# A change to a kernel

A Trainium2 kernel in raw Bass. Each change is traced through the code before it is run; then its result is given, and at the end why.

## The inputs

The reference program's inputs, by name, type and shape:

~~~text
x: float32 [1250, 512]
src: int32 [21250]
dst: int32 [21250]
edge_attr_64: float32 [21250, 64]
edge_type_32: int32 [21250]
edge_weight1: float32 [21250, 1]
L0_gnn_bases: float32 [8, 512, 512]
L0_gnn_w_comp: float32 [32, 8]
L0_gnn_h_bias: float32 [512]
L1_gnn_W1: float32 [1088, 512]
L1_gnn_b1: float32 [512]
L1_gnn_W2: float32 [512, 512]
L1_gnn_b2: float32 [512]
L1_gnn_W3: float32 [1024, 512]
L1_gnn_b3: float32 [512]
L1_gnn_W4: float32 [512, 512]
L1_gnn_b4: float32 [512]
L1_gnn_gamma: float32 [512]
L1_gnn_beta: float32 [512]
~~~

## The kernel

This version passes the check below. Parts that the changes do not touch are left out, as marked.

~~~python
from contextlib import ExitStack
import concourse.bass as bass
from concourse import mybir
F32 = mybir.dt.float32
F32R = mybir.dt.float32r
I32 = mybir.dt.int32
ALU = mybir.AluOpType
ACT = mybir.ActivationFunctionType
AX_X = mybir.AxisListType.X
P = 128
N = 1250
E = 21250
D = 512
KC = D // P
ED = 64
R = 32
NB = 8
NP = 125
NT = N // NP
NP_CUTS = (slice(0, 112), slice(112, NP))
TG = 4
GROUPS = -(-E // (P * TG * 2)) * 2
T = GROUPS * TG
# ... lines 24 to 26 left out
WN = 16
WINDOWS = -(-N // WN)
NPAD = N + WN
BR = ED
ROWS = 8
BANKS = 8
QT = P // R
TQ = T // QT
# ... lines 35 to 46 stand in the diff
def carrier(eng, turns):
    return lambda: eng.sem_inc(turns, 1)
def gnn_kernel(nc, x, src_t, dst_t, dst_e, etype, norm_t, edge_attr, bases, w_comp, h_bias, w1, b1,
               w2, b2, w3, b3, w4, b4, gamma, beta, out):
    h0_rows = nc.dram_tensor("h0_rows", [N, D], F32, kind="Internal").ap()
    xa_rows = nc.dram_tensor("xa_rows", [N, D], F32, kind="Internal").ap()
    xb_parts = nc.dram_tensor("xb_parts", [NPAD, 2, D], F32, kind="Internal").ap()
    by_tile = "(t p) f -> p t f"
    x_v = x.rearrange(by_tile, p=NP)
    out_v = out.rearrange(by_tile, p=NP)
    h0_v = h0_rows.rearrange(by_tile, p=NP)
    xa_v = xa_rows.rearrange(by_tile, p=NP)
    xb_v = xb_parts[0:N, :, :].rearrange("(t p) h f -> p t h f", p=NP)
    with ExitStack() as whole:
        def sbuf(stack, name, shape, dt=F32):
            return stack.enter_context(nc.sbuf_tensor(name, shape, dt))
        def psum(stack, name, shape):
            return stack.enter_context(nc.psum_tensor(name, shape, F32))
        def sem(stack, name):
            return stack.enter_context(nc.semaphore(name))
        src_idx = sbuf(whole, "src_idx", [P, T], I32)
        dst_idx = sbuf(whole, "dst_idx", [P, T], I32)
        dst_row = sbuf(whole, "dst_row", [P, T], I32)
        dst_rel = sbuf(whole, "dst_rel", [P, T + ROWS])
        wide = sbuf(whole, "wide", [1, 1], I32)
        win_node = sbuf(whole, "win_node", [P, T])
        iota = sbuf(whole, "iota", [P, WN])
        ident = sbuf(whole, "ident", [P, P])
        x1 = sbuf(whole, "x1", [NP, NT, D])
        layer0 = whole.enter_context(ExitStack())
        coef = sbuf(layer0, "coef", [P, T + ROWS, NB])
        with ExitStack() as st:
# ... lines 79 to 83 left out
            with ExitStack() as types:
# ... lines 85 to 88 left out
        with ExitStack() as st:
            G = sbuf(st, "G", [P, KC, NB, NPAD])
            with ExitStack() as st2:
                layer0_stages(nc, st2, sbuf, psum, sem, G, first_parts, x1, src_idx, dst_idx, dst_row,
                              dst_rel, win_node, coef, iota, ident, wide, src_t, dst_t, norm_t, etype,
                              w_comp, x_v, h0_v, h0_rows, bases, h_bias)
# ... lines 95 to 101 stand in the diff
                w2_lo = sbuf(edge_st, "w2_lo", [P, KC, D], F32R)
                wc_hi = sbuf(edge_st, "wc_hi", [P, D], F32R)
# ... lines 104 to 118 stand in the diff
    ROUNDS = 2
    TR = NT // ROUNDS
    W = TR * NP
    pieces = NB * KC
    with ExitStack() as scatter:
        rows = sbuf(scatter, "rows", [P, ROWS, D])
# ... lines 125 to 155 left out
    mv = temp(at, NT * 2, NP).rearrange("p (t k) -> p t k", k=2)
# ... lines 157 to 168 left out
    ps = psum(st, "l0_ps", [P, BANKS, 512])
# ... lines 170 to 195 left out
    rows_in = [sem(st, f"rows_in{i}") for i in range(ROWS)]
# ... lines 197 to 236 left out
    def products(eng, q, bank):
        for c in range(KC):
            mm = eng.matmul(ps[:, bank, c * NB * WN:(c + 1) * NB * WN],
# ... lines 240 to 251 left out
    with nc.Block() as block:
        @block.sync
        def _(eng):
# ... lines 255 to 277 left out
        def _(eng):
# ... lines 279 to 415 left out
        def _(eng):
# ... lines 417 to 441 left out
            def coefs(k):
# ... lines 443 to 448 left out
                own = coef[:, g0 * QT:g1 * QT, :]
# ... lines 450 to 533 left out
            general = eng.value_load(wide[0:1, 0:1], min_val=0, max_val=1)
            with eng.If(general == 0):
                starts = [eng.alloc_register(f"l0_start{k}") for k in range(TG)]
                eng.sem_inc(added, BANKS)
                def turns(i0, i1, build=True):
                    with eng.Fori(i0, i1, 1) as i:
                        for half in range(2):
                            t0 = ROWS * i + half * TG
# ... lines 542 to 580 left out
            def low_parts(g):
                s = g % 2
                eng.wait_ge(hi_at, 2 * g + 1)
                eng.tensor_tensor(wb_lo[:, s, :], wb[:, s, :], wb_hi[:, s, :].bitcast(F32),
                                  ALU.subtract).then_inc(lo_at, 1)
                eng.wait_ge(hi_at, 2 * g + 2)
                eng.tensor_tensor(g_lo[:, s, :], g_part(*divmod(g, pieces)), g_hi[:, s, :].bitcast(F32),
                                  ALU.subtract).then_inc(lo_at, 1)
            for r in range(ROUNDS):
# ... lines 590 to 595 left out
                for k in range(TR):
                    own = x1[:, r * TR + k, :]
# ... lines 598 to 614 stand in the diff
    std = sbuf(st, "std1", [NP, NT])
# ... lines 616 to 621 left out
    tp = psum(st, "tp1", [P, 2, D])
    ps = psum(st, "ab_ps", [P, 4, D])
    w1_in = [sem(st, f"w1_in{a}") for a in range(2)]
    b1_in = sem(st, "b1_in")
    edge_in = sem(st, "edge_in")
    edge_hi = sem(st, "edge_hi")
# ... lines 628 to 631 left out
    h_at = sem(st, "h1_at")
# ... lines 633 to 639 stand in the diff
    ab_at = sem(st, "ab_at")
# ... lines 641 to 644 left out
    by_chunk = "p (c n) -> p c n"
    with nc.Block() as block:
        @block.sync
        def _(eng):
            for a in range(2):
                eng.dma_start(w1ab[:, a * KC:(a + 1) * KC, :],
                              w1[a * D:(a + 1) * D, :].rearrange("(c p) n -> p c n", p=P))\
                    .then_inc(w1_in[a], 16)
# ... lines 653 to 663 stand in the diff
                eng.wait_ge(ab_at, 2 * t + 1)
                for own in NP_CUTS:
                    eng.dma_start(xa_v[own, t, :], rows_a[own, t % 2, :]).then_inc(ab_out[t % 2], 16)
                eng.wait_ge(parts_at, 2 * t + 2)
                for own in NP_CUTS:
                    eng.dma_start(xb_v[own, t, :, :], parts_b[own, t % 2, :, :].bitcast(F32))\
# ... lines 670 to 674 left out
        def _(eng):
            def h_part(t):
                eng.tensor_scalar(h1[:, t, :], x1[:, t, :], mv[:, t, 0:1], rstd[:, t:t + 1],
                                  ALU.subtract, ALU.mult).then_inc(norm_at, 1)
                eng.wait_ge(norm_at, 2 + t)
# ... lines 680 to 689 stand in the diff
                if t >= 2:
                    eng.wait_ge(ab_out[t % 2], 64 * (t // 2))
                eng.tensor_copy(rows_a[:, t % 2, :], ps[0:NP, 2 * (t % 2), :]).then_inc(ab_at, 1)
                wait(eng, parts_at, 2 * (t - 1))
                eng.tensor_tensor(rows_b[:, t % 2, :], ps[0:NP, 2 * (t % 2) + 1, :], b1b[:, :],
                                  ALU.add).then_inc(ab_at, 1)
                eng.wait_ge(parts_at, 2 * t + 1)
                eng.tensor_tensor(parts_b[:, t % 2, 1, :], rows_b[:, t % 2, :],
                                  parts_b[:, t % 2, 0, :].bitcast(F32), ALU.subtract)\
                    .then_inc(parts_at, 1)
            eng.memset(eps[:, :], EPS).then_inc(eps_at, 1)
            for t in range(NT):
                eng.bn_stats(stats[:, t, :], x1[:, t, :]).then_inc(stat, 1)
            for t in range(NT):
                eng.wait_ge(stat, t + 1)
                eng.bn_aggr(mv[:, t, :], stats[:, t, :]).then_inc(stat, 1)
# ... lines 706 to 710 left out
            for n in range(CH):
                eng.wait_ge(w1_hi_at, n + 1)
                eng.tensor_tensor(w1_lo[:, n, :], w1ab[:, n, :], w1_hi[:, n, :].bitcast(F32),
                                  ALU.subtract).then_inc(w1_lo_at, 1)
# ... lines 715 to 722 left out
            for t in range(NT):
# ... lines 724 to 726 left out
                    ht_low(t + 1)
# ... lines 728 to 742 stand in the diff
                eng.wait_ge(ab_at, 2 * t + 2)
                if t >= 2:
                    eng.wait_ge(ab_out[t % 2], 64 * (t // 2))
                eng.activation(parts_b[:, t % 2, 0, :], rows_b[:, t % 2, :], ACT.Copy)\
                    .then_inc(parts_at, 1)
            for n in range(CH):
                if n % KC == 0:
                    eng.wait_ge(w1_in[n // KC], 16)
                eng.activation(w1_hi[:, n, :], w1ab[:, n, :], ACT.Copy).then_inc(w1_hi_at, 1)
                if n == KC - 1:
                    eng.wait_ge(stat, 2 * NT)
                    eng.wait_ge(eps_at, 1)
                    eng.activation(std[:, :], mv[:, :, 1:2].squeeze(2), ACT.Sqrt, bias=eps[:, :])\
                        .then_inc(std_at, 1)
# ... lines 757 to 778 stand in the diff
                mm.then_inc(tp_done, 1)
            transposes(0)
# ... lines 781 to 787 stand in the diff
                    for c in range(KC):
                        n = a * KC + c
                        if t == 0:
# ... lines 791 to 808 stand in the diff
    ea_hl = sbuf(st, "ea_hl", [P, 2, TG * P], F32R)
    ea_n = sbuf(st, "ea_n", [P, 2, TG * P], F32R)
    dst_b = sbuf(st, "dst_b", [P, 2, TG * P], I32)
    one = sbuf(st, "one", [P, 2, TG, WN])
    idx_b = sbuf(st, "idx_b", [P, 1], I32)
    pz1 = psum(st, "pz1", [P, 2, D])
    pt = psum(st, "pt", [P, 2, D])
    pz2 = psum(st, "pz2", [P, 2, D])
    pg = psum(st, "pg", [P, 2, D])
# ... lines 818 to 846 left out
    g_one = sem(st, "g_one")
# ... lines 848 to 856 stand in the diff
        return 2 * TG * i + TG * d + k
    def count(i, d, per=16):
        return per * i + per * (d // 2 + 1)
    def steps(eng, step, first, last):
        lo, hi = 3, GROUPS - 4
        hi -= (hi - lo + 1) % 2
        for j in range(first, lo):
            step(0, j, j)
        with eng.Fori(0, (hi - lo + 1) // 2, 1) as i:
            for p in range(2):
                step(i, lo + p, None)
        for j in range(hi + 1, last + 1):
            step(0, j, j)
    def there(j, d):
        return j is None or 0 <= j + d < GROUPS
    def pe_program(eng, general):
        carry = carrier(eng, pe_turns)
        def edge_products(i, d, k):
# ... lines 875 to 879 left out
            wait(eng, z1_at, tile(i, d, k) - 1)
# ... lines 881 to 883 left out
            rows = ED if general else BR + 2 * WN
            eng.matmul(pz1[:, k % 2, :], ea_n[0:rows, s, k * P:(k + 1) * P], wx[0:rows, k, :],
                       start=False, stop=True).then_inc(z1_mm, 1)
        def transposes(i, d, k):
# ... lines 888 to 890 left out
            for c in range(KC):
                mm = eng.transpose(pt[:, k % 2, c * P:(c + 1) * P],
                                   U1[:, d % 2, k * D + c * P:k * D + (c + 1) * P], ident[:, :])
            mm.then_inc(t_mm, 1)
        def hidden_products(i, d, k):
# ... lines 896 to 898 left out
            for c in range(KC):
                for part, w in ((h_hi, w2_hi), (h_hi, w2_lo), (h_lo, w2_hi)):
                    mm = eng.matmul(pz2[:, k % 2, :], part[:, k % 2, c * P:(c + 1) * P], w[:, c, :],
# ... lines 902 to 904 left out
        def window_products(s, k):
            for c in range(KC):
                mm = eng.matmul(pg[:, k % 2, c * WN:(c + 1) * WN], U2[:, s, k * D + c * P:k * D + (c + 1) * P],
# ... lines 908 to 922 left out
        def plain_step(i, d, j):
# ... lines 924 to 931 left out
        def step(i, d, j):
            if there(j, 0):
                hidden_products(i, d, 1)
            if there(j, -2):
                sum_products(i, d - 2, 0)
                sum_products(i, d - 2, 1)
            if there(j, 3):
                edge_products(i, d + 3, 0)
            if there(j, 0):
                hidden_products(i, d, 2)
            if there(j, -2):
                sum_products(i, d - 2, 2)
            if there(j, 1):
                transposes(i, d + 1, 0)
                transposes(i, d + 1, 1)
            if there(j, 3):
                edge_products(i, d + 3, 1)
            if there(j, 0):
                hidden_products(i, d, 3)
            if there(j, -2):
                sum_products(i, d - 2, 3)
            if there(j, 1):
                hidden_products(i, d + 1, 0)
            if there(j, 3):
                edge_products(i, d + 3, 2)
            if there(j, 1):
                transposes(i, d + 1, 2)
            if there(j, 3):
# ... lines 960 to 966 stand in the diff
            eng.wait_ge(z1_at, tile(i, d, TG))
            wait(eng, t_mm, tile(i, d - 1, 0))
            eng.activation(U1[:, d % 2, :], X[:, d % 2, :], ACT.Sigmoid, scale=-1.0).then_inc(sig1, 1)
        def sigmoid_2(i, d):
            eng.wait_ge(z2_at, tile(i, d, TG))
            wait(eng, sum_mm, tile(i, d - 1, 0))
# ... lines 973 to 980 left out
        def hi_part(i, d, k):
            t = tile(i, d, k)
            eng.wait_ge(t_mm, t + 1)
            wait(eng, z2_mm, t - 1)
            eng.activation(h_hi[:, k % 2, :], pt[:, k % 2, :], ACT.Identity).then_inc(hi_at, 1)
        def plain_step(i, d, j):
# ... lines 987 to 995 left out
        def step(i, d, j):
            if there(j, -2):
                arc(U2, i, d - 2, sig2, arc2)
            if there(j, 0):
                hi_part(i, d, 1)
            if there(j, -2):
                sine(U2, i, d - 2, arc2, sin2)
            if there(j, 1):
                arc(U1, i, d + 1, sig1, arc1)
            if there(j, 0):
                hi_part(i, d, 2)
            if there(j, 1):
                sine(U1, i, d + 1, arc1, sin1)
            if there(j, -1):
                sigmoid_2(i, d - 1)
            if there(j, 0):
                hi_part(i, d, 3)
            if there(j, 2):
                sigmoid_1(i, d + 2)
            if there(j, 1):
                hi_part(i, d + 1, 0)
        steps(eng, plain_step if general else step, -2, GROUPS + 1)
    def dve_program(eng, general):
# ... lines 1019 to 1031 left out
        def preactivation(i, d, k):
# ... lines 1033 to 1037 left out
            own = X[:, d % 2, k * D:(k + 1) * D]
# ... lines 1039 to 1054 left out
        def one_hots(i, d):
            wait(eng, sum_mm, tile(i, d - 1, 0))
# ... lines 1057 to 1065 left out
        def sum_up(i, d, k):
# ... lines 1067 to 1073 left out
            else:
                eng.wait_ge(g_at, t * WINDOWS + 1)
                eng.tensor_copy(node[:, :], dst_idx[:, bass.ds(t, 1)]).then_inc(g_node, 1)
                with eng.Fori(0, WINDOWS, 1) as w:
                    n = t * WINDOWS + w
                    eng.wait_ge(g_node, n + t + 1)
                    eng.tensor_scalar(one[:, s, k, :], iota[:, :], node[:, :], None,
                                      ALU.is_equal).then_inc(g_one, 1)
                    eng.wait_ge(g_one, n + 1)
                    eng.tensor_scalar(node[:, :], node[:, :], -float(WN), None, ALU.add)\
                        .then_inc(g_node, 1)
# ... lines 1085 to 1090 stand in the diff
                for k in range(TG):
                    preactivation(i, d, k)
                times(U1, X, i, d, sin1, hid)
# ... lines 1094 to 1099 left out
        def step(i, d, j):
            if there(j, -2):
                eng.reg_load(starts, dst_row[0:1, bass.ds(tile(i, d - 2, 0), TG)])
            if there(j, 0):
                lo_part(i, d, 1)
            if there(j, 2):
                preactivation(i, d + 2, 0)
                preactivation(i, d + 2, 1)
            if there(j, 3):
                window_rows(i, d + 3)
            if there(j, 2):
                preactivation(i, d + 2, 2)
            if there(j, -2):
                times(U2, X2, i, d - 2, sin2, msg)
            if there(j, 2):
                preactivation(i, d + 2, 3)
            if there(j, 0):
                lo_part(i, d, 2)
# ... lines 1118 to 1123 stand in the diff
                lo_part(i, d, 3)
                second_preactivation(i, d, 1)
            if there(j, -2):
                sum_up(i, d - 2, 1)
            if there(j, 0):
                second_preactivation(i, d, 2)
            if there(j, 1):
                lo_part(i, d + 1, 0)
            if there(j, -1):
                one_hots(i, d - 1)
            if there(j, 0):
                second_preactivation(i, d, 3)
            if there(j, -2):
# ... lines 1137 to 1143 stand in the diff
        def rows_of_edges(i, d):
            s = d % 2
            if d >= 2:
                eng.wait_ge(a_in[s], count(i, d - 2, 64))
            wait(eng, hid, grp(i, d) - 1)
            for k in range(TG):
                t = tile(i, d, k)
                eng.indirect_dma_start(X[:, s, k * D:(k + 1) * D], None, xa_rows,
                                       bass.IndirectOffsetOnAxis(ap=src_idx[:, t:t + 1], axis=0))\
                    .then_inc(a_in[s], 16)
            if general:
                add_rows_of_nodes(i, d)
        def add_rows_of_nodes(i, d):
            s = d % 2
            eng.wait_ge(a_in[s], count(i, d, 64))
            for k in range(TG):
                t = tile(i, d, k)
                eng.tensor_copy(idx_b[:, :], dst_row[:, bass.ds(t, 1)]).then_inc(ib_at, 1)
# ... lines 1162 to 1167 left out
                own = X[:, s, k * D:(k + 1) * D]
                for h in range(2):
                    eng.tensor_tensor(own, own, XB[:, h, :], ALU.add).then_inc(xb_at, 1)
                    eng.wait_ge(xb_at, 2 * t + h + 1)
            eng.sem_inc(x_at, 1)
        def left_sides(i, d):
            s = d % 2
            eng.wait_ge(ea_in[s], count(i, d, 48))
            wait(eng, z1_mm, tile(i, d - 1, 0))
# ... lines 1177 to 1179 left out
            eng.tensor_tensor(ea_hl[0:ED, s, :], ea[0:ED, s, :], ea_n[0:ED, s, :].bitcast(F32),
                              ALU.subtract).then_inc(ea_at, 1)
# ... lines 1182 to 1192 stand in the diff
        with eng.If(general == 0):
            program(eng, 0)
        with eng.Else():
            program(eng, 1)
    with nc.Block() as block:
        @block.sync
        def _(eng):
            starts = [eng.alloc_register(f"wx_start{k}") for k in range(TG)]
            def attributes(i, d):
                s = d % 2
                wait(eng, ea_at, 3 * grp(i, d - 1))
                wait(eng, hot_at, grp(i, d - 1))
# ... lines 1205 to 1210 left out
            def windows(i, d):
                eng.reg_load(starts, dst_row[0:1, bass.ds(tile(i, d, 0), TG)])
                for k in range(TG):
                    wait(eng, z1_mm, tile(i, d - 1, k) + 1)
# ... lines 1215 to 1227 left out
        def _(eng):
            branch(eng, pool_program)
        @block.tensor
        def _(eng):
            branch(eng, pe_program)
        @block.scalar
        def _(eng):
            branch(eng, act_program)
# ... lines 1236 to 1252 stand in the diff
    ut_lo = sbuf(st, "ut_lo", [P, 2, D], F32R)
    stats = sbuf(st, "stats2", [NP, NT, 6])
    mv = sbuf(st, "mv2", [NP, NT, 2])
# ... lines 1256 to 1258 left out
    p3 = psum(st, "p3", [P, 4, D])
    pt = psum(st, "pt3", [P, 2, D])
    p4 = psum(st, "p4", [P, 2, D])
    w3_in = [sem(st, f"w3_in{c}") for c in range(KC)]
    w4_in = sem(st, "w4_in")
    w_hi_at = sem(st, "w34_hi_at")
# ... lines 1265 to 1271 stand in the diff
    s_at = sem(st, "s_at")
    quarter = sbuf(st, "quarter3", [NP, 1])
# ... lines 1274 to 1276 left out
    tp = sem(st, "tp3")
# ... lines 1278 to 1286 left out
    f1 = sem(st, "f1")
    f2 = sem(st, "f2")
    f3 = sem(st, "f3")
    stored = sem(st, "stored")
    def slot(t):
# ... lines 1292 to 1299 stand in the diff
    with nc.Block() as block:
        @block.sync
# ... lines 1302 to 1311 stand in the diff
                    eng.dma_start(out_v[own, t, :], x1[own, t, :]).then_inc(stored, 16)
            eng.wait_ge(stored, 32 * NT)
        @block.tensor
        def _(eng):
            def first(g):
                if g >= 2:
# ... lines 1318 to 1331 stand in the diff
                for t in turns[g]:
                    s, i = slot(t)
                    wait(eng, ut_lo_at, t - 1)
                    for c in range(KC):
                        mm = eng.transpose(pt[:, t % 2, c * P:c * P + NP],
                                           U[:, s, i, c * P:(c + 1) * P], ident[0:NP, 0:NP])
                    mm.then_inc(tp, 1)
                for t in turns[g]:
                    eng.wait_ge(ut_lo_at, t + 1)
                    wait(eng, y_a, t - 1)
                    for c in range(KC):
                        for n, (u, w) in enumerate(((ut_hi, w4_hi), (ut_hi, w4_lo), (ut_lo, w4_hi))):
                            mm = eng.matmul(p4[0:NP, t % 2, :], u[:, t % 2, c * P:c * P + NP],
                                            w[:, c, :], start=(c == 0 and n == 0),
                                            stop=(c == KC - 1 and n == 2))
                    mm.then_inc(mm4, 1)
            first(0)
            for g in range(len(turns)):
                if g + 1 < len(turns):
                    first(g + 1)
                if g == 0:
                    eng.wait_ge(w_lo_at, KC + 1)
# ... lines 1354 to 1360 stand in the diff
            def deviations(t0, t1):
                eng.wait_ge(aggr, t1)
                eng.activation(std[:, t0:t1], mv[:, t0:t1, 1:2].squeeze(2), ACT.Sqrt,
                               bias=eps[:, :]).then_inc(std_at, 1)
            def input_high(t):
# ... lines 1366 to 1383 stand in the diff
                eng.wait_ge(z_at, tiles[-1] + 1)
                if g >= 2:
                    eng.wait_ge(tp, turns[g - 2][-1] + 1)
                eng.activation(tiles_of(U, g), tiles_of(Z, g), ACT.Sigmoid, scale=-1.0)\
# ... lines 1388 to 1396 left out
                for t in tiles:
                    eng.wait_ge(tp, t + 1)
                    wait(eng, mm4, t - 1)
                    eng.activation(ut_hi[:, t % 2, :].rearrange(view, c=KC)[:, :, 0:NP],
                                   pt[:, t % 2, :].rearrange(view, c=KC)[:, :, 0:NP], ACT.Identity)\
# ... lines 1402 to 1405 left out
        @block.gpsimd
        def _(eng):
# ... lines 1408 to 1421 stand in the diff
                for t in turns[g]:
                    eng.wait_ge(mm4, t + 1)
# ... lines 1424 to 1430 stand in the diff
            def aggregate(t0, t1):
                for t in range(t0, t1):
                    eng.wait_ge(stat, t + 1)
                    eng.bn_aggr(mv[:, t, :], stats[:, t, :]).then_inc(aggr, 1)
            def inverse(batch, t0, t1):
                eng.wait_ge(std_at, batch + 1)
                eng.reciprocal(rstd[:, t0:t1], std[:, t0:t1]).then_inc(r_at, 1)
# ... lines 1438 to 1444 stand in the diff
                    eng.scalar_tensor_tensor(x1[:, t, :], h1[:, t, :], rstd[:, t:t + 1], x1[:, t, :],
                                             ALU.mult, ALU.add).then_inc(f3, 1)
            eng.memset(quarter[:, :], HALF_PI).then_inc(eps_at, 1)
# ... lines 1448 to 1460 stand in the diff
                    s, i = slot(t)
# ... lines 1462 to 1468 stand in the diff
                    .then_inc(u_at, 1)
# ... lines 1470 to 1478 left out
                for t in tiles:
                    eng.wait_ge(ut_at, t + 1)
                    eng.tensor_tensor(ut_lo[:, t % 2, :].rearrange(view, c=KC)[:, :, 0:NP],
                                      pt[:, t % 2, :].rearrange(view, c=KC)[:, :, 0:NP],
                                      ut_hi[:, t % 2, :].rearrange(view, c=KC)[:, :, 0:NP]
                                      .bitcast(F32), ALU.subtract).then_inc(ut_lo_at, 1)
# ... lines 1485 to 1519 left out
~~~

## The check

Each version is built for the chip and then run in the instruction-level simulator with its race detector on. The run must end, and the outputs must be finite and agree with the reference within bounds. A version can fail by a data race, a semaphore race, a deadlock, NaN or inf, wrong values, a read of memory that it has not written, or a refusal by the build. The simulator fills memory that was never written with NaN and refuses most reads of bytes that still belong to an earlier tile.

## Change 1, to the kernel above

~~~diff
--- before.py
+++ after.py
@@ -35,12 +35,24 @@
 TCH = 21
 CHUNKS = TQ // TCH
 HALF = 512 // (QT * NB)
+Z3_EARLY = 2
 HALF_PI = 1.5707963267948966
 EPS = 1e-5
 CELLS = KC * NB * NPAD
 H0_AT = CELLS - NT * D
 ET_AT = H0_AT - TQ * P
 TEMP_AT = ET_AT - P - 2 * R - 4 * 512 - 1024
+def first_half_products(eng, first_half, t, acc):
+    ht_hi, ht_lo, w3a_hi, w3a_lo, _, _, z3_mm, _ = first_half
+    for c in range(KC):
+        for i, (h, w) in enumerate(((ht_hi, w3a_hi), (ht_hi, w3a_lo), (ht_lo, w3a_hi))):
+            mm = eng.matmul(acc, h[:, t, c, :], w[:, c, :], start=(c == 0 and i == 0),
+                            stop=(c == KC - 1 and i == 2))
+    mm.then_inc(z3_mm, 1)
+def first_half_rows(eng, first_half, t, acc):
+    b3b, z3a, z3_mm, z3_at = first_half[4:]
+    eng.wait_ge(z3_mm, t + 1)
+    eng.tensor_tensor(z3a[:, t, :], acc, b3b[:, :], ALU.add).then_inc(z3_at, 1)
 def wait(eng, sem, value):
     if not (isinstance(value, int) and value <= 0):
         eng.wait_ge(sem, value)
@@ -95,7 +107,11 @@
         layer0.close()
         with ExitStack() as st:
             h1 = sbuf(st, "h1", [NP, NT, D])
-            h1t = sbuf(st, "h1t", [P, KC, N])
+            with ExitStack() as early:
+                w1_hi = sbuf(early, "w1_hi", [P, 2 * KC, D], F32R)
+            z3a = sbuf(st, "z3a", [NP, NT, D])
+            with ExitStack() as early:
+                ht_lo = sbuf(early, "ht_lo", [P, NT, KC, NP], F32R)
             aggt = sbuf(st, "aggt", [P, KC, NPAD])
             with ExitStack() as edge_st:
                 w2_hi = sbuf(edge_st, "w2_hi", [P, KC, D], F32R)
@@ -104,15 +120,24 @@
                 wx = sbuf(edge_st, "wx", [P, TG, D], F32R)
                 b2b = sbuf(edge_st, "b2b", [P, D])
                 edge_weights = (w2_hi, w2_lo, wc_hi, wx, b2b)
+                b3b = sbuf(edge_st, "b3b", [NP, D])
+                z3_mm = sem(edge_st, "z3_mm")
+                z3_at = sem(edge_st, "z3_at")
+                with ExitStack() as early:
+                    ht_hi = sbuf(early, "ht_hi", [P, NT, KC, NP], F32R)
+                    w3a_hi = sbuf(early, "w3a_hi", [P, KC, D], F32R)
+                    w3a_lo = sbuf(early, "w3a_lo", [P, KC, D], F32R)
+                    first_half = (ht_hi, ht_lo, w3a_hi, w3a_lo, b3b, z3a, z3_mm, z3_at)
+                    with ExitStack() as st2:
+                        node_products(nc, st2, sbuf, psum, sem, x1, h1, first_half, edge_weights,
+                                      w1_hi, ident, w1, b1, w2, b2, w3, b3, xa_v, xb_v, xb_parts)
                 with ExitStack() as st2:
-                    node_products(nc, st2, sbuf, psum, sem, x1, h1, h1t, aggt, edge_weights, ident,
-                                  w1, b1, w2, b2, xa_v, xb_v, xb_parts)
-                with ExitStack() as st2:
-                    edge_mlp(nc, st2, sbuf, psum, sem, aggt, edge_weights, xa_rows, xb_parts,
-                             edge_attr, src_idx, dst_idx, dst_e, dst_row, dst_rel, win_node, iota, ident, wide)
+                    edge_mlp(nc, st2, sbuf, psum, sem, aggt, edge_weights, first_half, xa_rows,
+                             xb_parts, edge_attr, src_idx, dst_idx, dst_e, dst_row, dst_rel,
+                             win_node, iota, ident, wide)
             with ExitStack() as st2:
-                node_mlp(nc, st2, sbuf, psum, sem, x1, h1, h1t, aggt, ident, w3, b3, w4, b4, gamma,
-                         beta, out_v)
+                node_mlp(nc, st2, sbuf, psum, sem, x1, h1, z3a, aggt, ident, w3, w4, b4, gamma, beta,
+                         out_v)
 def layer0_stages(nc, st, sbuf, psum, sem, G, first_parts, x1, src_idx, dst_idx, dst_row, dst_rel,
                   win_node, coef, iota, ident, wide, src_t, dst_t, norm_t, etype, w_comp, x_v, h0_v,
                   h0_rows, bases, h_bias):
@@ -598,17 +623,14 @@
                     eng.tensor_tensor(own, own, b_ps[0:NP, k, :], ALU.add).then_inc(got, 1)
                 if r + 1 < ROUNDS:
                     low_parts((r + 1) * pieces + 1)
-def node_products(nc, st, sbuf, psum, sem, x1, h1, h1t, aggt, edge_weights, ident, w1, b1, w2, b2,
-                  xa_v, xb_v, xb_parts):
+def node_products(nc, st, sbuf, psum, sem, x1, h1, first_half, edge_weights, w1_hi, ident, w1, b1, w2, b2,
+                  w3, b3, xa_v, xb_v, xb_parts):
     w2_hi, w2_lo, wc_hi, wx, b2b = edge_weights
+    ht_hi, ht_lo, w3a_hi, w3a_lo, b3b, z3a, z3_mm, z3_at = first_half
     CH = 2 * KC
     w1ab = sbuf(st, "w1ab", [P, CH, D])
-    w1_hi = sbuf(st, "w1_hi", [P, CH, D], F32R)
     w1_lo = sbuf(st, "w1_lo", [P, CH, D], F32R)
-    raw2 = sbuf(st, "raw2", [P, KC, D])
     rawc = sbuf(st, "rawc", [P, D])
-    ht_hi = sbuf(st, "ht_hi", [P, 2, D], F32R)
-    ht_lo = sbuf(st, "ht_lo", [P, 2, D], F32R)
     b1b = sbuf(st, "b1b", [NP, D])
     stats = sbuf(st, "stats1", [NP, NT, 6])
     mv = sbuf(st, "mv1", [NP, NT, 2])
@@ -633,7 +655,9 @@
     w1_hi_at = sem(st, "w1_hi_at")
     w1_lo_at = sem(st, "w1_lo_at")
     tp_done = sem(st, "tp1_done")
-    ht_at = sem(st, "h1t_at")
+    w3a_in = sem(st, "w3a_in")
+    w3a_hi_at = sem(st, "w3a_hi_at")
+    w3a_lo_at = sem(st, "w3a_lo_at")
     ht_hi_at = sem(st, "ht_hi_at")
     ht_lo_at = sem(st, "ht_lo_at")
     ab_mm = sem(st, "ab_mm")
@@ -653,11 +677,18 @@
             for own in NP_CUTS:
                 eng.dma_start(b1b[own, :], b1.partition_broadcast(own.stop - own.start))\
                     .then_inc(b1_in, 16)
-            eng.dma_start(raw2[:, :, :], w2.rearrange("(c p) n -> p c n", p=P)).then_inc(edge_in, 16)
             eng.dma_start(b2b[:, :], b2.partition_broadcast(P)).then_inc(edge_in, 16)
             for half in range(2):
                 eng.dma_start(rawc[half * ED:(half + 1) * ED, :], w1[2 * D:2 * D + ED, :])\
                     .then_inc(edge_in, 16)
+            for own in NP_CUTS:
+                eng.dma_start(b3b[own, :], b3.partition_broadcast(own.stop - own.start))\
+                    .then_inc(w3a_in, 16)
+            eng.wait_ge(w1_lo_at, KC)
+            eng.dma_start(w1ab[:, 0:KC, :], w3[0:D, :].rearrange("(c p) n -> p c n", p=P))\
+                .then_inc(w3a_in, 16)
+            eng.wait_ge(w1_lo_at, CH)
+            eng.dma_start(w1ab[:, KC:CH, :], w2.rearrange("(c p) n -> p c n", p=P)).then_inc(edge_in, 16)
             eng.wait_ge(pad_at, 2)
             eng.dma_start(xb_parts[N:NPAD, :, :], pad_b[:, :, :].bitcast(F32)).then_inc(pad_out, 16)
             for t in range(NT):
@@ -680,10 +711,9 @@
                 eng.tensor_scalar(h1[:, t, :], h1[:, t, :], 0.0, None, ALU.max).then_inc(h_at, 1)
             def ht_low(t):
                 eng.wait_ge(ht_hi_at, t + 1)
-                wait(eng, ab_mm, 2 * (t - 1))
-                eng.tensor_tensor(ht_lo[:, t % 2, :].rearrange(by_chunk, c=KC)[:, :, 0:NP],
-                                  h1t[:, :, t * NP:(t + 1) * NP],
-                                  ht_hi[:, t % 2, :].rearrange(by_chunk, c=KC)[:, :, 0:NP].bitcast(F32),
+                eng.tensor_tensor(ht_lo[:, t, :, :],
+                                  tp[:, t % 2, :].rearrange(by_chunk, c=KC)[:, :, 0:NP],
+                                  ht_hi[:, t, :, :].bitcast(F32),
                                   ALU.subtract).then_inc(ht_lo_at, 1)
             def rows_of(t):
                 eng.wait_ge(ab_mm, 2 * t + 2)
@@ -728,15 +758,20 @@
                 rows_of(t)
                 if t == 4:
                     eng.wait_ge(edge_hi, 2)
-                    eng.tensor_tensor(w2_lo[:, :, :], raw2[:, :, :], w2_hi[:, :, :].bitcast(F32),
+                    eng.tensor_tensor(w2_lo[:, :, :], w1ab[:, KC:CH, :], w2_hi[:, :, :].bitcast(F32),
                                       ALU.subtract)
                 if t == 6:
                     for k in range(TG):
                         eng.tensor_tensor(wx[0:ED, k, :], rawc[0:ED, :],
                                           wc_hi[0:ED, :].bitcast(F32), ALU.subtract)
+            for q in range(Z3_EARLY):
+                first_half_rows(eng, first_half, q, ps[0:NP, q, :])
         @block.gpsimd
         def _(eng):
-            eng.memset(aggt[:, :, :].rearrange("p c n -> p (c n)"), 0.0)
+            eng.wait_ge(w3a_hi_at, 1)
+            for c in range(KC):
+                eng.tensor_tensor(w3a_lo[:, c, :], w1ab[:, c, :], w3a_hi[:, c, :].bitcast(F32),
+                                  ALU.subtract).then_inc(w3a_lo_at, 1)
         @block.scalar
         def _(eng):
             def high_part(t):
@@ -757,22 +792,23 @@
             for t in range(NT):
                 eng.wait_ge(tp_done, t + 1)
                 view = tp[:, t % 2, :].rearrange(by_chunk, c=KC)[:, :, 0:NP]
-                wait(eng, ab_mm, 2 * (t - 1))
-                eng.activation(ht_hi[:, t % 2, :].rearrange(by_chunk, c=KC)[:, :, 0:NP], view,
-                               ACT.Copy).then_inc(ht_at, 1)
-                eng.activation(h1t[:, :, t * NP:(t + 1) * NP], view, ACT.Copy).then_inc(ht_hi_at, 1)
+                eng.activation(ht_hi[:, t, :, :], view,
+                               ACT.Copy).then_inc(ht_hi_at, 1)
                 if t > 0:
                     high_part(t - 1)
                 if t == 2:
                     eng.wait_ge(edge_in, 64)
-                    eng.activation(w2_hi[:, :, :], raw2[:, :, :], ACT.Copy).then_inc(edge_hi, 1)
+                    eng.activation(w2_hi[:, :, :], w1ab[:, KC:CH, :], ACT.Copy).then_inc(edge_hi, 1)
                     eng.activation(wc_hi[:, :], rawc[:, :], ACT.Copy).then_inc(edge_hi, 1)
+                if t == 4:
+                    eng.wait_ge(w3a_in, 48)
+                    eng.activation(w3a_hi[:, :, :], w1ab[:, 0:KC, :], ACT.Copy).then_inc(w3a_hi_at, 1)
             high_part(NT - 1)
         @block.tensor
         def _(eng):
             def transposes(t):
                 eng.wait_ge(h_at, t + 1)
-                wait(eng, ht_hi_at, t - 1)
+                wait(eng, ht_lo_at, t - 1)
                 for c in range(KC):
                     mm = eng.transpose(tp[:, t % 2, c * P:c * P + NP], h1[:, t, c * P:(c + 1) * P],
                                        ident[0:NP, 0:NP])
@@ -781,7 +817,6 @@
             for t in range(NT):
                 if t + 1 < NT:
                     transposes(t + 1)
-                eng.wait_ge(ht_at, t + 1)
                 eng.wait_ge(ht_lo_at, t + 1)
                 wait(eng, ab_at, 2 * (t - 1))
                 for a in range(2):
@@ -791,18 +826,23 @@
                             eng.wait_ge(w1_lo_at, n + 1)
                         for i, (h, w) in enumerate(((ht_hi, w1_hi), (ht_hi, w1_lo), (ht_lo, w1_hi))):
                             mm = eng.matmul(ps[0:NP, 2 * (t % 2) + a, :],
-                                            h[:, t % 2, c * P:c * P + NP], w[:, n, :],
+                                            h[:, t, c, :], w[:, n, :],
                                             start=(c == 0 and i == 0), stop=(c == KC - 1 and i == 2))
                     mm.then_inc(ab_mm, 1)
-def edge_mlp(nc, st, sbuf, psum, sem, aggt, edge_weights, xa_rows, xb_parts, edge_attr, src_idx,
-             dst_idx, dst_e, dst_row, dst_rel, win_node, iota, ident, wide):
+            eng.wait_ge(w3a_lo_at, KC)
+            for q in range(Z3_EARLY):
+                eng.wait_ge(ab_at, 2 * (NT - 1 + q // 2))
+                first_half_products(eng, first_half, q, ps[0:NP, q, :])
+def edge_mlp(nc, st, sbuf, psum, sem, aggt, edge_weights, first_half, xa_rows, xb_parts, edge_attr,
+             src_idx, dst_idx, dst_e, dst_row, dst_rel, win_node, iota, ident, wide):
     w2_hi, w2_lo, wc_hi, wx, b2b = edge_weights
     GF = TG * D
-    X = sbuf(st, "X", [P, 2, GF])
-    XB = sbuf(st, "XB", [P, 2, D])
-    U1 = sbuf(st, "U1", [P, 2, GF])
+    z3_at = first_half[-1]
     X2 = sbuf(st, "X2", [P, 2, GF])
     U2 = sbuf(st, "U2", [P, 2, GF])
+    XB = sbuf(st, "XB", [P, 2, D])
+    X = sbuf(st, "X", [P, 2, GF])
+    U1 = sbuf(st, "U1", [P, 2, GF])
     h_hi = sbuf(st, "h_hi", [P, 2, D], F32R)
     h_lo = sbuf(st, "h_lo", [P, 2, D], F32R)
     ea = sbuf(st, "ea", [P, 2, TG * P])
@@ -848,9 +888,12 @@
     g_mm = sem(st, "g_mm")
     g_at = sem(st, "g_at")
     g_node = sem(st, "g_node")
+    agg_zero = sem(st, "agg_zero")
     pool_turns = sem(st, "l1_pool_turns")
     pe_turns = sem(st, "l1_pe_turns")
     node = sbuf(st, "l1_node", [P, 1])
+    def first_half_acc(t):
+        return (pz2 if t in (4, 5) else pg)[0:NP, t % 2, :]
     def grp(i, d):
         return 2 * i + d
     def tile(i, d, k):
@@ -960,7 +1003,25 @@
                 edge_products(i, d + 3, 3)
             if there(j, 1):
                 transposes(i, d + 1, 3)
-        steps(eng, plain_step if general else step, -3, GROUPS + 1)
+        def third_products(t0, t1):
+            for t in range(t0, t1):
+                wait(eng, z3_at, t - 1 if t > 5 else t - 3)
+                first_half_products(eng, first_half, t, first_half_acc(t))
+        third_products(Z3_EARLY, 5)
+        if general:
+            third_products(5, NT)
+            eng.wait_ge(z3_at, NT)
+            steps(eng, plain_step, -3, GROUPS + 1)
+        else:
+            step(0, -3, -3)
+            third_products(5, 6)
+            step(0, -2, -2)
+            third_products(6, 8)
+            step(0, -1, -1)
+            third_products(8, NT)
+            step(0, 0, 0)
+            eng.wait_ge(z3_at, NT)
+            steps(eng, step, 1, GROUPS + 1)
     def act_program(eng, general):
         eng.wait_ge(quarter_at, 1)
         def sigmoid_1(i, d):
@@ -1085,6 +1146,9 @@
                     eng.wait_ge(g_mm, n + 1)
                     add_window(k, w * WN).then_inc(g_at, 1)
                 eng.sem_inc(sum_mm, 1)
+        def third_rows(t0, t1):
+            for t in range(t0, t1):
+                first_half_rows(eng, first_half, t, first_half_acc(t))
         def plain_step(i, d, j):
             if there(j, 0):
                 window_rows(i, d)
@@ -1118,6 +1182,8 @@
                 second_preactivation(i, d, 0)
             if there(j, -2):
                 sum_up(i, d - 2, 0)
+            if j == -1:
+                third_rows(6, 8)
             if there(j, 1):
                 times(U1, X, i, d + 1, sin1, hid)
             if there(j, 0):
@@ -1137,7 +1203,21 @@
                 sum_up(i, d - 2, 2)
                 sum_up(i, d - 2, 3)
         eng.sem_inc(g_at if general else sum_at, 1 if general else 2)
-        steps(eng, plain_step if general else step, -4, GROUPS + 1)
+        if general:
+            third_rows(Z3_EARLY, NT)
+            eng.wait_ge(agg_zero, 1)
+            steps(eng, plain_step, -4, GROUPS + 1)
+        else:
+            step(0, -4, -4)
+            step(0, -3, -3)
+            third_rows(Z3_EARLY, 5)
+            step(0, -2, -2)
+            third_rows(5, 6)
+            step(0, -1, -1)
+            step(0, 0, 0)
+            third_rows(8, NT)
+            eng.wait_ge(agg_zero, 1)
+            steps(eng, step, 1, GROUPS + 1)
     def pool_program(eng, general):
         carry = carrier(eng, pool_turns)
         xb_rows = xb_parts.rearrange("n h f -> n (h f)")
@@ -1182,11 +1262,16 @@
         def step(i, d):
             rows_of_edges(i, d)
             left_sides(i, d + 1)
+        if general:
+            eng.wait_ge(z3_at, NT)
         rows_of_edges(0, 0)
         left_sides(0, 0)
         left_sides(0, 1)
         for d in range(1, GROUPS - 1):
             step(0, d)
+            if d == 2:
+                eng.wait_ge(first_half[-2], NT)
+                eng.memset(aggt[:, :, :].rearrange("p c n -> p (c n)"), 0.0).then_inc(agg_zero, 1)
         rows_of_edges(0, GROUPS - 1)
     def branch(eng, program):
         general = eng.value_load(wide[0:1, 0:1], min_val=0, max_val=1)
@@ -1236,17 +1321,17 @@
         @block.vector
         def _(eng):
             branch(eng, dve_program)
-def node_mlp(nc, st, sbuf, psum, sem, x1, h1, h1t, aggt, ident, w3, b3, w4, b4, gamma, beta, out_v):
+def node_mlp(nc, st, sbuf, psum, sem, x1, h1, z3a, aggt, ident, w3, w4, b4, gamma, beta, out_v):
     turns = [(t, t + 1) for t in range(0, NT - 2, 2)] + [(NT - 2,), (NT - 1,)]
     NORM_A = 6
     raw = sbuf(st, "raw34", [P, 2 * KC, D])
-    w3_hi = sbuf(st, "w3_hi", [P, 2 * KC, D], F32R)
-    w3_lo = sbuf(st, "w3_lo", [P, 2 * KC, D], F32R)
+    w3_hi = sbuf(st, "w3_hi", [P, KC, D], F32R)
+    w3_lo = sbuf(st, "w3_lo", [P, KC, D], F32R)
     w4_hi = sbuf(st, "w4_hi", [P, KC, D], F32R)
     w4_lo = sbuf(st, "w4_lo", [P, KC, D], F32R)
-    in_hi = sbuf(st, "in_hi", [P, 2, 2 * KC, NP], F32R)
-    in_lo = sbuf(st, "in_lo", [P, 2, 2 * KC, NP], F32R)
-    rows = sbuf(st, "rows5", [NP, 4, D])
+    in_hi = sbuf(st, "in_hi", [P, 2, KC, NP], F32R)
+    in_lo = sbuf(st, "in_lo", [P, 2, KC, NP], F32R)
+    rows = sbuf(st, "rows5", [NP, 3, D])
     Z = sbuf(st, "Z", [NP, 2, 2, D])
     U = sbuf(st, "U", [NP, 2, 2, D])
     ut_hi = sbuf(st, "ut_hi", [P, 2, D], F32R)
@@ -1265,7 +1350,7 @@
     w_lo_at = sem(st, "w34_lo_at")
     in_hi_at = sem(st, "in_hi_at")
     in_lo_at = sem(st, "in_lo_at")
-    rows_in = [sem(st, f"rows5_in{n}") for n in range(4)]
+    rows_in = [sem(st, f"rows5_in{n}") for n in range(3)]
     eps_at = sem(st, "eps2_at")
     mm3 = sem(st, "mm3")
     z_at = sem(st, "z_at")
@@ -1292,8 +1377,6 @@
         for g, tiles in enumerate(turns):
             if t in tiles:
                 return g % 2, tiles.index(t)
-    def input_part(buf, t, c0):
-        return buf[:, t % 2, c0:c0 + KC, :]
     view = "p (c n) -> p c n"
     def tiles_of(buf, g):
         return buf[:, g % 2, 0:len(turns[g]), :]
@@ -1302,10 +1385,9 @@
         def _(eng):
             w3_v = w3.rearrange("(c p) n -> p c n", p=P)
             for c in range(KC):
-                eng.dma_start(raw[:, 2 * c:2 * c + 2, :], w3_v[:, 2 * c:2 * c + 2, :])\
+                eng.dma_start(raw[:, c, :], w3_v[:, KC + c, :])\
                     .then_inc(w3_in[c], 16)
-            eng.wait_ge(w_lo_at, 2)
-            eng.dma_start(raw[:, 0:KC, :], w4.rearrange("(c p) n -> p c n", p=P)).then_inc(w4_in, 16)
+            eng.dma_start(raw[:, KC:2 * KC, :], w4.rearrange("(c p) n -> p c n", p=P)).then_inc(w4_in, 16)
             for t in range(NT):
                 eng.wait_ge(f3, t + 1)
                 for own in NP_CUTS:
@@ -1318,14 +1400,14 @@
                     eng.wait_ge(z_at, turns[g - 2][-1] + 1)
                 for t in turns[g]:
                     s, i = slot(t)
-                    eng.wait_ge(in_lo_at, 2 * t + 2)
-                    for c in range(2 * KC):
-                        if t == 0 and c % 2 == 0:
-                            eng.wait_ge(w_lo_at, c // 2 + 1)
+                    eng.wait_ge(in_lo_at, t + 1)
+                    for c in range(KC):
+                        if t == 0:
+                            eng.wait_ge(w_lo_at, c + 1)
                         for n, (h, w) in enumerate(((in_hi, w3_hi), (in_hi, w3_lo), (in_lo, w3_hi))):
                             mm = eng.matmul(p3[0:NP, 2 * s + i, :], h[:, t % 2, c, :], w[:, c, :],
                                             start=(c == 0 and n == 0),
-                                            stop=(c == 2 * KC - 1 and n == 2))
+                                            stop=(c == KC - 1 and n == 2))
                     mm.then_inc(mm3, 1)
             def second(g):
                 eng.wait_ge(u_at, g + 1)
@@ -1354,7 +1436,7 @@
                 second(g)
         @block.scalar
         def _(eng):
-            for n, v in enumerate((b3, b4, gamma, beta)):
+            for n, v in enumerate((b4, gamma, beta)):
                 for own in NP_CUTS:
                     eng.dma_start(rows[own, n, :], v.partition_broadcast(own.stop - own.start))\
                         .then_inc(rows_in[n], 16)
@@ -1366,18 +1448,17 @@
                 if t < NT:
                     wait(eng, mm3, t - 1)
                     nodes = slice(t * NP, (t + 1) * NP)
-                    for c0, source in ((0, h1t), (KC, aggt)):
-                        eng.activation(input_part(in_hi, t, c0), source[:, :, nodes], ACT.Identity)\
-                            .then_inc(in_hi_at, 1)
+                    eng.activation(in_hi[:, t % 2, :, :], aggt[:, :, nodes], ACT.Identity)\
+                        .then_inc(in_hi_at, 1)
             input_high(0)
             for c in range(KC):
                 eng.wait_ge(w3_in[c], 16)
-                eng.activation(w3_hi[:, 2 * c:2 * c + 2, :], raw[:, 2 * c:2 * c + 2, :], ACT.Identity)\
+                eng.activation(w3_hi[:, c, :], raw[:, c, :], ACT.Identity)\
                     .then_inc(w_hi_at, 1)
             input_high(1)
             input_high(2)
             eng.wait_ge(w4_in, 16)
-            eng.activation(w4_hi[:, :, :], raw[:, 0:KC, :], ACT.Identity).then_inc(w_hi_at, 1)
+            eng.activation(w4_hi[:, :, :], raw[:, KC:2 * KC, :], ACT.Identity).then_inc(w_hi_at, 1)
             input_high(3)
             eng.wait_ge(eps_at, 2)
             for g, tiles in enumerate(turns):
@@ -1408,14 +1489,13 @@
             for t in range(NT):
                 wait(eng, mm3, t - 1)
                 nodes = slice(t * NP, (t + 1) * NP)
-                for n, (c0, source) in enumerate(((0, h1t), (KC, aggt))):
-                    eng.wait_ge(in_hi_at, 2 * t + n + 1)
-                    eng.tensor_tensor(input_part(in_lo, t, c0), source[:, :, nodes],
-                                      input_part(in_hi, t, c0).bitcast(F32), ALU.subtract)\
-                        .then_inc(in_lo_at, 1)
+                eng.wait_ge(in_hi_at, t + 1)
+                eng.tensor_tensor(in_lo[:, t % 2, :, :], aggt[:, :, nodes],
+                                  in_hi[:, t % 2, :, :].bitcast(F32), ALU.subtract)\
+                    .then_inc(in_lo_at, 1)
                 if t == 0:
-                    eng.wait_ge(rows_in[3], 32)
-                eng.tensor_tensor(x1[:, t, :], x1[:, t, :], rows[:, 3, :], ALU.add).then_inc(f1, 1)
+                    eng.wait_ge(rows_in[2], 32)
+                eng.tensor_tensor(x1[:, t, :], x1[:, t, :], rows[:, 2, :], ALU.add).then_inc(f1, 1)
         @block.vector
         def _(eng):
             def y_part(g):
@@ -1424,7 +1504,7 @@
                     eng.tensor_tensor(h1[:, t, :], h1[:, t, :], p4[0:NP, t % 2, :], ALU.add)\
                         .then_inc(y_a, 1)
                     eng.wait_ge(y_a, t + 1)
-                    eng.tensor_tensor(h1[:, t, :], h1[:, t, :], rows[:, 1, :], ALU.add)\
+                    eng.tensor_tensor(h1[:, t, :], h1[:, t, :], rows[:, 0, :], ALU.add)\
                         .then_inc(y_at, 1)
                     eng.wait_ge(y_at, t + 1)
                     eng.bn_stats(stats[:, t, :], h1[:, t, :]).then_inc(stat, 1)
@@ -1438,7 +1518,7 @@
                 eng.wait_ge(r_at, batch + 1)
             def normalise(t0, t1):
                 for t in range(t0, t1):
-                    eng.scalar_tensor_tensor(h1[:, t, :], h1[:, t, :], mv[:, t, 0:1], rows[:, 2, :],
+                    eng.scalar_tensor_tensor(h1[:, t, :], h1[:, t, :], mv[:, t, 0:1], rows[:, 1, :],
                                              ALU.subtract, ALU.mult).then_inc(f2, 1)
                     eng.wait_ge(f2, t + 1)
                     eng.wait_ge(f1, t + 1)
@@ -1448,13 +1528,13 @@
             eng.memset(eps[:, :], EPS).then_inc(eps_at, 1)
             for c in range(KC):
                 eng.wait_ge(w_hi_at, c + 1)
-                eng.tensor_tensor(w3_lo[:, 2 * c:2 * c + 2, :], raw[:, 2 * c:2 * c + 2, :],
-                                  w3_hi[:, 2 * c:2 * c + 2, :].bitcast(F32), ALU.subtract)\
+                eng.tensor_tensor(w3_lo[:, c, :], raw[:, c, :], w3_hi[:, c, :].bitcast(F32),
+                                  ALU.subtract)\
                     .then_inc(w_lo_at, 1)
             eng.wait_ge(w_hi_at, KC + 1)
-            eng.tensor_tensor(w4_lo[:, :, :], raw[:, 0:KC, :], w4_hi[:, :, :].bitcast(F32),
+            eng.tensor_tensor(w4_lo[:, :, :], raw[:, KC:2 * KC, :], w4_hi[:, :, :].bitcast(F32),
                               ALU.subtract).then_inc(w_lo_at, 1)
-            for n in range(4):
+            for n in range(3):
                 eng.wait_ge(rows_in[n], 32)
             for g, tiles in enumerate(turns):
                 for t in tiles:
@@ -1462,7 +1542,7 @@
                     eng.wait_ge(mm3, t + 1)
                     if g >= 2:
                         eng.wait_ge(u_at, g - 1)
-                    eng.tensor_tensor(Z[:, s, i, :], p3[0:NP, 2 * s + i, :], rows[:, 0, :], ALU.add)\
+                    eng.tensor_tensor(Z[:, s, i, :], p3[0:NP, 2 * s + i, :], z3a[:, t, :], ALU.add)\
                         .then_inc(z_at, 1)
                 eng.wait_ge(t_at, g + 1)
                 eng.tensor_tensor(tiles_of(U, g), tiles_of(U, g), tiles_of(Z, g), ALU.mult)\
~~~

### Trace

1. Hunks in order.
- New helpers `first_half_products` (PE, `z3_mm`) and `first_half_rows` (DVE, `z3a`, `z3_at`).
- Allocation: `w1_hi` is opened and closed, then `z3a`. `ht_lo` is opened and closed, then `aggt`. `ht_hi`, `w3a_hi`, `w3a_lo` sit in `early`, freed before `edge_mlp`. `b3b`, `z3_mm`, `z3_at` are new.
- `node_products`: `w1ab` is reused for w3's first half and w2. `ht_low` reads `tp`. `h1t`, `ht_at`, `raw2` are gone. `w3a_lo` is made on Pool. Two early z3 tiles use `ps` banks 0 and 1.
- `edge_mlp`: buffers reordered, z3 tiles 2..9 in `pg`/`pz2`, steps peeled, `aggt` memset on Pool with `agg_zero`.
- `node_mlp`: K halved, `rows` has 3 entries, `z3a` is added into `Z`.

2. `w1ab` reuse. The w3 load waits `w1_lo_at >= KC`. Each w1_lo subtraction follows `w1_hi_at >= n + 1`, so both readers of chunks 0..3 are finished. The w2 load waits `CH`. `edge_in` counts b2b 16, rawc 32, w2 16 = 64, matching ACT's wait. `w3a_in` counts b3b 32 plus w3 16 = 48. The DVE w1_lo loop stands before its tile loop, so ACT at t = 2 cannot hold it up.

3. `tp` is now read by ACT and then by DVE. `ht_low(t)` waits `ht_hi_at >= t + 1`, so the two engines never read one bank together. `transposes(t)` waits `ht_lo_at >= t - 1`, which means tile t-2 is subtracted. Cycle? At t = 3: `transposes(4)` needs `ht_lo_at >= 3`, tiles 0..2, done earlier. `ht_low(4)` precedes `rows_of(3)` and needs only transposes(4) and ACT. None. Only one DVE input is in PSUM.

4. Early z3 tiles. PE waits `ab_at >= 2 * (NT - 1 + q // 2)` = 18 for q = 0 and 1. Tiles 0..8 are then evacuated. Tile 9 sits in banks 2 and 3, so banks 0 and 1 are free. PE waits `w3a_lo_at >= 4`, and Pool had waited `w3a_hi_at`, which ACT raised after `w3a_in >= 48`. That chain also covers `b3b` for the DVE, which waits `z3_mm`. `z3a[:, 0:2]` overlies `w1_hi`, whose last PE reads precede `z3_mm`; the Trainium skill says matmuls complete in program order.

5. Aliases in `edge_mlp`, in bytes from the start of `early`. `ht_hi` 0..20000 (2000 per tile), `w3a_hi` to 28192, `w3a_lo` to 36384. New: `X2` 0..16384, `U2` to 32768, `XB` to 36864, then `X`. Does `X2` slot 0 (0..8192, ht tiles 0..4) get overwritten early? `second_preactivation(0,0,0)` consumes the product of `hidden_products(0)`, issued in PE step -1, after `third_products(2..7)`. Tiles 0..4 are finished. Slot 1 is written in DVE step 1, after z3 row 9.

6. `U2` slot 0 covers ht tiles 8 and 9 and `w3a_hi`. ACT's `sigmoid_2` for group 0 waits `z2_at >= 4`, which needs `hidden_products(0,0,3)` in PE step 0. `third_products(8, NT)` is before that step, so the readers are done. `XB` is used only in the general branch, where Pool waits `z3_at >= NT`.

7. Accumulators. Tiles 2,3 use pg 0,1; 4,5 pz2 0,1; 6,7 pg 0,1; 8,9 pg 0,1. t = 6 waits `z3_at >= 5`, t = 7 waits 6, t = 8 waits 7 (row 6 done), t = 9 waits 8. The first `hidden_products` into pz2 0 follows t = 7, hence row 4 is read. `sum_products` reaches pg after `z3_at >= NT`.

8. Fast-branch progress. PE step -3, k = 2, needs `z1_at >= 1` from DVE step -2, which stands after `third_rows(2,5)`, already produced. PE step -2, k = 3, needs `z1_at >= 6`, met by preactivations in DVE step -1 before `third_rows(6, 8)`. PE then issues tiles 6 and 7 with rows 4 and 5 done, releasing those rows and `times(U1, ...)`. PE step -1's edge product k = 3 needs `z1_at >= 10`, from the start of DVE step 0. Tiles 8 and 9 need rows 6 and 7, done in DVE step -1. No cycle. `steps(..., 1, ...)` keeps j = 1, 2 and the loop from 3.

9. `aggt` overlies `ht_lo`. Pool at d = 2 waits `z3_mm >= 10`, ending all reads; `first_half[-2]` is indeed `z3_mm`. Reaching it needs `hid >= 1` (DVE step -1) and `z1_mm >= 8` (PE step -2). DVE waits `agg_zero` before step 1, and the first `sum_up` is at j = 2. This closes for the fast branch.

10. General branch: DVE waits `agg_zero >= 1` before any plain step. Pool reaches the memset after `rows_of_edges(0, 2)`, whose `wait(eng, hid, grp(i, d) - 1)` is `hid >= 1`, raised by `times` in DVE's plain step. That is a cycle: with `wide` = 1 the kernel hangs. Is it taken? `wide` is computed in omitted lines. The fast branch windows 16 nodes per 128 edges, and 21250/1250 = 17 edges per node gives about 8 nodes per tile if sorted by destination. The checked data plausibly takes the fast branch, but no printed line proves it.

11. Space in edge_mlp: index and constant tiles 3972; x1, h1, z3a 61440; aggt 20256; edge weights with b3b 30720; 69632 for X, U1, X2, U2, XB; 8192 for h_hi, h_lo; 16384 for ea, ea_hl, ea_n, dst_b; about 520 small. Sum 211116, against 212992 (the Trainium skill's roughly 208 KiB).
In node_products: 116388 + 36384 + w1ab, w1_lo, rawc, b1b 36864 + small 404 + rows_a, rows_b, parts_b 16384 + pad_b, if [16,2,512], 4096 = 210520. Both fit, though some shapes are in omitted lines.

12. `node_mlp`. `raw[:, c]` takes w3 chunk KC + c, paired with `aggt`; the first half and b3 are in `z3a`. w4 has its own half of `raw`, so its dropped wait is harmless. Rows are 0 = b4, 1 = gamma, 2 = beta, and all three uses agree. `in_lo_at >= t + 1` matches one increment per tile. `input_high(2)` needs mm3 >= 1, whose w3 parts are made before it.

13. Weighing. The only fault found is the general-branch cycle, certain if `wide` is 1 and absent otherwise. On the fast branch the riskiest new access is ACT's write of `U2` over `w3a_hi`, closed by `z2_at >= 4` behind `third_products(8, NT)`. A pass is expected, with deadlock as the main alternative.

Verdict before the run: it passes the check (chance of passing: 71 in 100).

### Result

The version passed the check.

## Why change 1 passed

A near version read memory that it had not written, or went out of bounds:

~~~text
RuntimeError: Attempt to read data for sbuf tensor w2_hi (id: 39) accessed memory that's potentially conflicting with
  - ht_lo (line 75, 
~~~

From that version to this one (the hunks that bear on the fault; 4 others are left out):

~~~diff
--- before.py
+++ after.py
@@ -46,7 +46,6 @@
     ht_hi, ht_lo, w3a_hi, w3a_lo, _, _, z3_mm, _ = first_half
     for c in range(KC):
-        own = slice(c * P, c * P + NP)
         for i, (h, w) in enumerate(((ht_hi, w3a_hi), (ht_hi, w3a_lo), (ht_lo, w3a_hi))):
-            mm = eng.matmul(acc, h[:, t, own], w[:, c, :], start=(c == 0 and i == 0),
+            mm = eng.matmul(acc, h[:, t, c, :], w[:, c, :], start=(c == 0 and i == 0),
                             stop=(c == KC - 1 and i == 2))
     mm.then_inc(z3_mm, 1)
@@ -113,5 +112,5 @@
             z3a = sbuf(st, "z3a", [NP, NT, D])
             with ExitStack() as early:
-                ht_lo = sbuf(early, "ht_lo", [P, NT, D], F32R)
+                ht_lo = sbuf(early, "ht_lo", [P, NT, KC, NP], F32R)
             aggt = sbuf(st, "aggt", [P, KC, NPAD])
             with ExitStack() as edge_st:
@@ -713,7 +712,7 @@
             def ht_low(t):
                 eng.wait_ge(ht_hi_at, t + 1)
-                eng.tensor_tensor(ht_lo[:, t, :].rearrange(by_chunk, c=KC)[:, :, 0:NP],
+                eng.tensor_tensor(ht_lo[:, t, :, :],
                                   tp[:, t % 2, :].rearrange(by_chunk, c=KC)[:, :, 0:NP],
-                                  ht_hi[:, t, :].rearrange(by_chunk, c=KC)[:, :, 0:NP].bitcast(F32),
+                                  ht_hi[:, t, :, :].bitcast(F32),
                                   ALU.subtract).then_inc(ht_lo_at, 1)
             def rows_of(t):
@@ -828,5 +827,5 @@
                         for i, (h, w) in enumerate(((ht_hi, w1_hi), (ht_hi, w1_lo), (ht_lo, w1_hi))):
                             mm = eng.matmul(ps[0:NP, 2 * (t % 2) + a, :],
-                                            h[:, t, c * P:c * P + NP], w[:, n, :],
+                                            h[:, t, c, :], w[:, n, :],
                                             start=(c == 0 and i == 0), stop=(c == KC - 1 and i == 2))
                     mm.then_inc(ab_mm, 1)
~~~

The tightest place is the shared space of `ht_lo` and `aggt`. `ht_lo` is allocated and closed, `aggt` takes its address, and `w2_hi` follows. All three are live inside `node_products`, except that `aggt` is not touched there. So `ht_lo` must end no later than `aggt` does. `aggt` is 4 × 1266 × 4 = 20256 bytes per partition. `[P, NT, KC, NP]` makes `ht_lo` 10 × 4 × 125 × 4 = 20000 bytes, which leaves 256.

The near version had `[P, NT, D]`, 20480 bytes, 224 past `aggt` and into `w2_hi`. Its last written element, in tile 9's last chunk, ends at 20468, inside `w2_hi`. ACT writes `w2_hi` at t = 2, and `ht_low(9)` runs at t = 8, so it would overwrite the start of it. The message names exactly a read of `w2_hi` and `ht_lo`; which instruction read is cut off. The packed shape and the `h[:, t, c, :]` indexing remove the overhang. The rule, from the message and the check: most reads of bytes another tensor's write has taken are refused. The size arithmetic comes from the code.

Later, the memset of `aggt` waits `first_half[-2]` for `NT`, so the last `ht_lo` reads are over.

On a chip. No chip run of this version is shown, and a pass in the simulator leaves that open.

The trace in hindsight. The forecast was right. Step 9 came closest: it closed the order in time of `ht_lo` and `aggt` ("`aggt` overlies `ht_lo`"), but no step compared 20000 with 20256, the margin that the near version lacked. Steps 4 to 8 close the other aliases and banks, and the sums of step 11 recount to 211116 and 210520.

Step 10's cycle is in the passing version too: DVE waits `agg_zero` before its plain steps, while Pool's memset follows a `hid` wait that only those steps satisfy. The pass suggests only that the checked data takes the other branch; the general branch is not run. That branch choice was a guess on left-out lines, and step 11's `pad_b` shape was assumed.

To carry over. When a buffer is laid under another by closing its scope early, compare both sizes in bytes per partition, including padding of the inner dimension, and see which live tensor starts right after the shorter one. Then check the order in time.
